# A change to a kernel

A Trainium2 kernel in raw Bass. Each change is traced through the code before it is run; then its result is given, and at the end why.

## The inputs

From the reference program:

~~~python
kernel_name = 'mk_conv_seq_d2_conv_nchw256_r2_99af2b'
~~~

The reference program's inputs, by name, type and shape:

~~~text
x: float32 [16, 128, 32, 32]
L0_conv_conv_w: float32 [128, 128]
L0_conv_bn_gamma: float32 [128]
L0_conv_bn_beta: float32 [128]
L0_conv_convW_w: float32 [128, 256, 3, 3]
L0_conv_convW_b: float32 [128]
L0_conv_bnW_gamma: float32 [128]
L0_conv_bnW_beta: float32 [128]
L1_conv_W: float32 [128, 128]
L1_conv_b: float32 [128]
~~~

## The kernel

This version passes the check below. Lines that stand in the diff are not repeated here, as marked.

~~~python
# ... lines 1 to 7 stand in the diff
    ACT = mybir.ActivationFunctionType
    IMAGES, CH, H, W = x.shape
    PIX = H * W
    HALF = PIX // 2
    BANDS = 4
    BAND = PIX // BANDS
    BANK = 512
    BH, BW = H // 2, W // 2
    TAPS = 9
    PITCH = W + 1
    SPLIT = (H + 2) * PITCH + 1
    COLS = H * PITCH + 1
    ROWS = H + 1
    EPS = 1e-5
# ... lines 22 to 27 stand in the diff
    with ctx:
        def sb(name, shape, dt=fp32):
            return ctx.enter_context(nc.sbuf_tensor(name, shape, dt))
        def sem(name):
            return ctx.enter_context(nc.semaphore(name))
        def at(ap, off, dims):
            return bass.AP(ap.tensor, ap.offset + off, [list(ap.ap[0])] + [list(d) for d in dims])
        y = sb("y", [CH, (IMAGES * ROWS + 1) * W])
        z = sb("z", [CH, IMAGES, PIX])
        x_hi = [sb(f"x_hi{k}", [CH, SPLIT], fp32r) for k in range(2)]
        x_lo = [sb(f"x_lo{k}", [CH, SPLIT], fp32r) for k in range(2)]
        r_hi = [sb(f"r_hi{k}", [CH, SPLIT], fp32r) for k in range(2)]
        r_lo = [sb(f"r_lo{k}", [CH, SPLIT], fp32r) for k in range(2)]
        w3_hi = sb("w3_hi", [CH, 2 * TAPS * CH], fp32r)
# ... lines 42 to 63 stand in the diff
        w2_in = sem("w2_in")
# ... lines 65 to 78 stand in the diff
        bands_normed = sem("bands_normed")
        r_made = sem("r_made")
        x_hi_set = sem("x_hi_set")
        r_hi_set = sem("r_hi_set")
        x_split = sem("x_split")
# ... lines 84 to 93 stand in the diff
        out_sent = sem("out_sent")
        def slot(n):
            return y[:, bass.ds(n * (ROWS * W) + W, PIX)]
        def zslot(n):
            return z[:, n, :] if isinstance(n, int) else z[:, bass.ds(n, 1), :].rearrange("p a q -> p (a q)")
        def inner(t):
            return at(t[:, :], PITCH + 1, [[PITCH, H], [1, W]])
        def rows(ap):
# ... lines 102 to 112 stand in the diff
                    sp.wait_ge(x_in[k], g * 16)
                    n = g * XQ + k
                    sp.dma_start(slot(n), x_img[:, bass.ds(n, 1), :]).then_inc(x_in[k], 16)
            with sp.Fori(0, IMAGES) as n:
                sp.wait_ge(out_ready, n + 1)
                sp.dma_start(out_img[:, bass.ds(n, 1), :], slot(n)).then_inc(out_sent, 16)
# ... lines 119 to 209 stand in the diff
                    ins = nc.scalar.activation(zb[:, b * BAND:(b + 1) * BAND], zb[:, b * BAND:(b + 1) * BAND],
                                               ACT.Relu, bias=bn1[:, 5, b:b + 1], scale=bn1[:, 4, b:b + 1])
                ins.then_inc(bands_normed, 1)
            def split_r(n, k):
# ... lines 214 to 246 stand in the diff
            def after(base, back=0):
                dve.wait_ge(dve_done, base + (count[0] - back))
# ... lines 249 to 307 stand in the diff
            after(0)
            V.tensor_scalar(bn1[:, 0, :], mv1[:, :, 1], EPS, None, ALU.add).then_inc(var1_ready, 1)
            def newton(out_r, t, v, s):
                chain(out_r, s, op=V.reciprocal)
                chain(t, out_r, out_r, ALU.mult, op=V.tensor_tensor)
                chain(t, t, v, ALU.mult, op=V.tensor_tensor)
                chain(t, t, -0.5, 1.5, ALU.mult, ALU.add, op=V.tensor_scalar)
                chain(out_r, out_r, t, ALU.mult, op=V.tensor_tensor)
            dve.wait_ge(var1_ready, 1)
            dve.wait_ge(sd1_ready, 1)
            newton(bn1[:, 2, :], bn1[:, 3, :], bn1[:, 0, :], bn1[:, 1, :])
            chain(bn1[:, 4, :], bn1[:, 2, :], g1, 0.5, ALU.mult, ALU.mult, op=V.tensor_scalar)
# ... lines 320 to 385 stand in the diff
                step(V.tensor_tensor(p1, pair(col_mid, 0), pair(col_mid, 1), ALU.min))
                after(base, 1)
                step(V.tensor_tensor(p2, pair(col_mid, 0), pair(col_mid, 1), ALU.max))
                after(base)
# ... lines 390 to 446 stand in the diff
    from concourse.bass_utils import run_bass_kernel_spmd
    nc = bacc.Bacc("TRN2", target_bir_lowering=False, num_devices=1)
    w3 = np.asarray(inputs["L0_conv_convW_w"])
    o, i = w3.shape[:2]
    half = i // 2
    w3_t = w3.reshape(o, 2, half, 9).transpose(2, 1, 3, 0).reshape(half, 18, o)
    arrays = {
        "x": inputs["x"],
        "w1_t": np.asarray(inputs["L0_conv_conv_w"]).T,
        "gamma1": inputs["L0_conv_bn_gamma"],
        "beta1": inputs["L0_conv_bn_beta"],
        "w3_t": w3_t,
# ... lines 459 to 465 stand in the diff
    arrays = {k: np.ascontiguousarray(v) for k, v in arrays.items()}
    aps = [nc.dram_tensor(k, v.shape, mybir.dt.from_np(v.dtype), kind="ExternalInput").ap() for k, v in arrays.items()]
    shape = arrays["x"].shape
    out = nc.dram_tensor("out", shape, mybir.dt.float32, kind="ExternalOutput").ap()
    wavelet_conv_median_kernel(nc, *aps, out)
    r = run_bass_kernel_spmd(nc, [arrays], core_ids=[0])
    return r.results[0]["out"]
~~~

## The check

Each version is built for the chip and then run in the instruction-level simulator with its race detector on. The run must end, and the outputs must be finite and agree with the reference within bounds. A version can fail by a data race, a semaphore race, a deadlock, NaN or inf, wrong values, a read of memory that it has not written, or a refusal by the build. The simulator fills memory that was never written with NaN and refuses most reads of bytes that still belong to an earlier tile.

## Change 1, to the kernel above

~~~diff
--- before.py
+++ after.py
@@ -1,7 +1,7 @@
 import concourse.bass as bass
 from concourse import mybir
 from contextlib import ExitStack
-def wavelet_conv_median_kernel(nc, x, w1_t, gamma1, beta1, w3_t, bias3, gamma3, beta3, gamma3_row, w2_t, bias2, out):
+def wavelet_conv_median_kernel(nc, x, w1_t, gamma1, beta1, w3_t, bias3, gamma3, beta3, w2_t, bias2, out):
     fp32 = mybir.dt.float32
     fp32r = mybir.dt.float32r
     ALU = mybir.AluOpType
@@ -22,6 +22,8 @@
     LOW = -1.0e30
     XQ = 4
     PAIRS = IMAGES // 2
+    LEAD = 4
+    ACT_SHARE = 3
     x_img = x.rearrange("n c h w -> c n (h w)")
     out_img = out.rearrange("n c h w -> c n (h w)")
     ctx = ExitStack()
@@ -42,22 +44,26 @@
         w3_lo = sb("w3_lo", [CH, 2 * TAPS * CH], fp32r)
         w1 = sb("w1", [CH, CH])
         w2 = sb("w2", [CH, CH])
-        scratch = sb("scratch", [CH, 2 * PIX + 3 * COLS])
-        tmp1 = scratch[:, 0:PIX]
-        tmp2 = scratch[:, PIX:2 * PIX]
-        col_lo, col_mid, col_hi = (scratch[:, 2 * PIX + k * COLS:2 * PIX + (k + 1) * COLS] for k in range(3))
-        w3_raw = scratch[:, 2 * PIX:2 * PIX + 2 * TAPS * CH]
-        sgn_row = scratch[:, 2 * PIX + 2 * TAPS * CH:2 * PIX + 2 * TAPS * CH + CH]
+        sorted_cols = sb("sorted_cols", [CH, 3 * COLS])
+        col_lo, col_mid, col_hi = (sorted_cols[:, k * COLS:(k + 1) * COLS] for k in range(3))
+        row_pairs = [sorted_cols[:, k * PIX:(k + 1) * PIX] for k in range(2)]
+        odd_rows = [sorted_cols[:, 2 * PIX + k * HALF:2 * PIX + (k + 1) * HALF] for k in range(2)]
+        W3_SLOTS = -(-2 * TAPS * CH // PIX)
+        w3_raw = at(z[:, IMAGES - W3_SLOTS, :], 0, [[1, 2 * TAPS * CH]])
+        syn = sb("syn", [CH, PIX])
         vec = sb("vec", [CH, 6])
         g1, b1, cb3, g3, b3, cb2 = (vec[:, k:k + 1] for k in range(6))
         stats1 = sb("stats1", [CH, BANDS, PAIRS, 6])
-        stats3 = sb("stats3", [CH, 2 * IMAGES, 6])
         mv1 = sb("mv1", [CH, BANDS, 2])
-        mv3 = sb("mv3", [CH, 2])
         bn1 = sb("bn1", [CH, 6, BANDS])
+        y_sum = sb("y_sum", [CH, IMAGES + 1])
+        y_sq = sb("y_sq", [CH, IMAGES + 1])
+        neg_shift = sb("neg_shift", [CH, 1])
+        sgn = sb("sgn", [CH, 1])
         bn3 = sb("bn3", [CH, 12])
-        conv_ps = ctx.enter_context(nc.psum_tensor("conv_ps", [CH, 2, 2, BANK], fp32))
-        one_ps = ctx.enter_context(nc.psum_tensor("one_ps", [CH, 2, 2, BANK], fp32))
+        conv_ps = ctx.enter_context(nc.psum_tensor("conv_ps", [CH, 2, PIX], fp32))
+        one_ps = ctx.enter_context(nc.psum_tensor("one_ps", [CH, 2, PIX], fp32))
+        tmp1, tmp2 = one_ps[:, 0, :], one_ps[:, 1, :]
         x_in = [sem(f"x_in{k}") for k in range(XQ)]
         vec_in = sem("vec_in")
         w1_in = sem("w1_in")
@@ -65,14 +71,17 @@
         w3_in = sem("w3_in")
         pads_set = sem("pads_set")
         w1_halved = sem("w1_halved")
-        bands_split = sem("bands_split")
         z_made = sem("z_made")
-        z_kept = sem("z_kept")
+        odd_kept = sem("odd_kept")
+        rows_split = sem("rows_split")
+        bands_made = sem("bands_made")
         dve_done = sem("dve_done")
+        pool_passed = sem("pool_passed")
         act_passed = sem("act_passed")
-        w3_signed = sem("w3_signed")
+        syn_half = sem("syn_half")
         w3_hi_set = sem("w3_hi_set")
         w3_ready = sem("w3_ready")
+        sgn_ready = sem("sgn_ready")
         var1_ready = sem("var1_ready")
         sd1_ready = sem("sd1_ready")
         bn1_ready = sem("bn1_ready")
@@ -84,10 +93,14 @@
         r_split = sem("r_split")
         conv_done = sem("conv_done")
         y_kept = sem("y_kept")
+        shift_set = sem("shift_set")
+        squares_summed = sem("squares_summed")
+        med_made = sem("med_made")
         var3_ready = sem("var3_ready")
         sd3_ready = sem("sd3_ready")
         bn3_ready = sem("bn3_ready")
         med_normed = sem("med_normed")
+        x1_made = sem("x1_made")
         med_ready = sem("med_ready")
         mix_done = sem("mix_done")
         out_ready = sem("out_ready")
@@ -102,11 +115,16 @@
             return ap.rearrange("p (h w) -> p h w", w=W)
         def fl(t):
             return t.bitcast(fp32)
+        def even_rows(ap):
+            return at(ap, 0, [[2 * W, BH], [1, W]])
+        def other_rows(ap):
+            return at(ap, W, [[2 * W, BH], [1, W]])
         block = ctx.enter_context(nc.Block())
         @block.sync
         def _(sp):
+            sp.dma_start(slot(0), x_img[:, 0, :]).then_inc(x_in[0], 16)
             sp.dma_start(w1[:, :], w1_t).then_inc(w1_in, 16)
-            for n in range(XQ):
+            for n in range(1, XQ):
                 sp.dma_start(slot(n), x_img[:, n, :]).then_inc(x_in[n], 16)
             with sp.Fori(1, IMAGES // XQ) as g:
                 for k in range(XQ):
@@ -119,91 +137,160 @@
             sp.wait_ge(out_sent, 16 * IMAGES)
         @block.gpsimd
         def _(pool):
+            G = nc.gpsimd
+            def passed(s, value):
+                pool.wait_ge(s, value)
+                pool.sem_inc(pool_passed, 1)
             for t in x_hi + x_lo + r_hi + r_lo:
                 f = fl(t[:, :])
-                nc.gpsimd.memset(f[:, 0:PITCH + 1], 0.0)
-                nc.gpsimd.memset(at(f, 2 * PITCH, [[PITCH, H - 1]]), 0.0)
-                nc.gpsimd.memset(f[:, (H + 1) * PITCH:SPLIT], 0.0)
-            nc.gpsimd.memset(at(y[:, :], 0, [[ROWS * W, IMAGES + 1], [1, W]]), LOW).then_inc(pads_set, 1)
+                G.memset(f[:, 0:PITCH + 1], 0.0)
+                G.memset(at(f, 2 * PITCH, [[PITCH, H - 1]]), 0.0)
+                G.memset(f[:, (H + 1) * PITCH:SPLIT], 0.0)
+            G.memset(at(y[:, :], 0, [[ROWS * W, IMAGES + 1], [1, W]]), LOW).then_inc(pads_set, 1)
+            def analyse_columns(n, k):
+                passed(rows_split, n + 1)
+                even = at(row_pairs[k], 0, [[HALF, 2], [2, BAND]])
+                odd = at(row_pairs[k], 1, [[HALF, 2], [2, BAND]])
+                G.tensor_tensor(at(zslot(n), 0, [[BAND, 2], [1, BAND]]), even, odd, ALU.add)
+                G.tensor_tensor(at(zslot(n), HALF, [[BAND, 2], [1, BAND]]), even, odd, ALU.subtract).then_inc(bands_made, 1)
+            for n in range(4):
+                analyse_columns(n, n % 2)
+            pool.wait_ge(w3_ready, 2)
+            with pool.Fori(2, PAIRS) as p:
+                for k in range(2):
+                    analyse_columns(p * 2 + k, k)
+            def prepare(n, k):
+                passed(bands_normed, n + 1)
+                zb = zslot(n)
+                a_h = at(zb, 0, [[BAND, 2], [1, BAND]])
+                v_d = at(zb, HALF, [[BAND, 2], [1, BAND]])
+                G.tensor_tensor(at(syn[:, :], 0, [[HALF, 2], [2, BAND]]), a_h, v_d, ALU.add)
+                G.tensor_tensor(at(syn[:, :], 1, [[HALF, 2], [2, BAND]]), a_h, v_d, ALU.subtract).then_inc(syn_half, 1)
+                passed(syn_half, n - 1)
+                low, high = rows(syn[:, 0:HALF]), rows(syn[:, HALF:PIX])
+                G.tensor_tensor(even_rows(zb), low, high, ALU.add)
+                G.tensor_tensor(other_rows(zb), low, high, ALU.subtract).then_inc(r_made, 1)
+                passed(x_hi_set, n + 1)
+                G.tensor_tensor(inner(x_lo[k]), rows(slot(n)), fl(inner(x_hi[k])), ALU.subtract).then_inc(x_split, 1)
+                passed(r_hi_set, n + 1)
+                G.tensor_tensor(inner(r_lo[k]), rows(zslot(n)), fl(inner(r_hi[k])), ALU.subtract).then_inc(r_split, 1)
+            pool.wait_ge(r_made, 2)
+            with pool.Fori(1, PAIRS) as p:
+                for k in range(2):
+                    prepare(p * 2 + k, k)
             for n in range(IMAGES):
                 pool.wait_ge(med_normed, n + 1)
-                nc.gpsimd.memset(at(zslot(n), 0, [[(H - 1) * W, 2], [W - 1, 2]]), 0.0).then_inc(med_ready, 1)
+                G.memset(at(zslot(n), 0, [[(H - 1) * W, 2], [W - 1, 2]]), 0.0).then_inc(med_ready, 1)
         @block.tensor
         def _(pe):
-            def bands_through_w1(n, k, reuse):
-                pe.wait_ge(bands_split, n + 1)
-                if reuse:
-                    pe.wait_ge(z_kept, n - 1)
+            def banks(ps, k, b):
+                return ps[:, k, b * BANK:(b + 1) * BANK]
+            def through_w1(n):
+                pe.wait_ge(x_in[n % XQ], 16 * (n // XQ + 1))
+                if n >= 2:
+                    pe.wait_ge(rows_split, n - 1)
                 for b in range(2):
-                    mm = nc.tensor.matmul(one_ps[:, k, b, :], w1[:, :], zslot(n)[:, b * BANK:(b + 1) * BANK], start=True, stop=True)
+                    mm = nc.tensor.matmul(banks(one_ps, n % 2, b), w1[:, :], slot(n)[:, b * BANK:(b + 1) * BANK],
+                                          start=True, stop=True)
                 mm.then_inc(z_made, 1)
+            PARTS = ((w3_lo, 0), (w3_hi, 0), (w3_hi, 1))
+            def conv_tap(k, half, parts, tap, bs):
+                dy, dx = tap // 3, tap % 3
+                col = (half * TAPS + tap) * CH
+                for i, (wt, part) in enumerate(PARTS):
+                    for b in bs:
+                        rhs = at(parts[part][:, :], (b * (H // 2) + dy) * PITCH + dx, [[PITCH, H // 2], [1, W]])
+                        mm = nc.tensor.matmul(banks(conv_ps, k, b), wt[:, col:col + CH], rhs,
+                                              start=half == 1 and tap == 0 and i == 0,
+                                              stop=half == 0 and tap == TAPS - 1 and i == 2)
+                return mm
+            def conv_x(k, bs=(0, 1)):
+                for tap in range(TAPS):
+                    conv_tap(k, 1, (x_hi[k], x_lo[k]), tap, bs)
+            def conv_r(k, bs=(0, 1)):
+                for tap in range(TAPS):
+                    mm = conv_tap(k, 0, (r_hi[k], r_lo[k]), tap, bs)
+                mm.then_inc(conv_done, 1)
+            taps = [(n, tap) for n in range(2) for tap in range(TAPS)]
             pe.wait_ge(w1_halved, 1)
-            for n in range(2):
-                bands_through_w1(n, n, False)
-            with pe.Fori(1, PAIRS) as p:
-                for k in range(2):
-                    bands_through_w1(p * 2 + k, k, True)
-            def conv_half(k, half, hi, lo, first, last):
-                for tap in range(TAPS):
-                    dy, dx = tap // 3, tap % 3
-                    col = (half * TAPS + tap) * CH
-                    for i, (wt, src) in enumerate(((w3_lo, hi), (w3_hi, hi), (w3_hi, lo))):
-                        for b in range(2):
-                            rhs = at(src[:, :], (b * (H // 2) + dy) * PITCH + dx, [[PITCH, H // 2], [1, W]])
-                            mm = nc.tensor.matmul(conv_ps[:, k, b, :], wt[:, col:col + CH], rhs,
-                                                  start=first and tap == 0 and i == 0,
-                                                  stop=last and tap == TAPS - 1 and i == 2)
-                return mm
-            def conv_x(n, k):
-                pe.wait_ge(x_split, n + 1)
-                conv_half(k, 1, x_hi[k], x_lo[k], True, False)
-            def conv_r(n, k):
-                pe.wait_ge(r_split, n + 1)
-                conv_half(k, 0, r_hi[k], r_lo[k], False, True).then_inc(conv_done, 1)
-            pe.wait_ge(w3_ready, 1)
-            pe.wait_ge(pads_set, 1)
-            for n in range(2):
-                conv_x(n, n)
-            for n in range(2):
-                conv_r(n, n)
-            with pe.Fori(1, PAIRS) as p:
+            for n in range(IMAGES):
+                through_w1(n)
+                if n == LEAD:
+                    pe.wait_ge(pads_set, 1)
+                    pe.wait_ge(w3_ready, 1)
+                    pe.wait_ge(x_split, 2)
+                if n >= LEAD:
+                    k, tap = taps.pop(0)
+                    conv_tap(k, 1, (x_hi[k], x_lo[k]), tap, (0, 1))
+            for k, tap in taps:
+                conv_tap(k, 1, (x_hi[k], x_lo[k]), tap, (0, 1))
+            pe.wait_ge(w3_ready, 2)
+            for k in range(2):
+                pe.wait_ge(r_split, k + 1)
+                conv_r(k)
+            with pe.Fori(1, PAIRS - 1) as p:
                 for k in range(2):
                     n = p * 2 + k
-                    pe.wait_ge(y_kept, n - 1)
-                    conv_x(n, k)
-                    conv_r(n, k)
-            def mix(n, k, reuse):
+                    pe.wait_ge(squares_summed, n - 1)
+                    pe.wait_ge(x_split, n + 1)
+                    conv_x(k)
+                    pe.wait_ge(r_split, n + 1)
+                    conv_r(k)
+            n = IMAGES - 2
+            pe.wait_ge(squares_summed, n - 1)
+            pe.wait_ge(x_split, n + 1)
+            conv_x(0)
+            pe.wait_ge(r_split, n + 1)
+            conv_r(0)
+            pe.wait_ge(squares_summed, n)
+            pe.wait_ge(x_split, n + 2)
+            pe.wait_ge(r_split, n + 2)
+            for b in range(2):
+                conv_x(1, (b,))
+                conv_r(1, (b,))
+            def mix(n, k):
                 pe.wait_ge(med_ready, n + 1)
-                if reuse:
-                    pe.wait_ge(out_ready, n - 1)
                 for b in range(2):
-                    mm = nc.tensor.matmul(one_ps[:, k, b, :], w2[:, :], zslot(n)[:, b * BANK:(b + 1) * BANK], start=True, stop=True)
+                    mm = nc.tensor.matmul(banks(conv_ps, k, b), w2[:, :], zslot(n)[:, b * BANK:(b + 1) * BANK], start=True, stop=True)
                 mm.then_inc(mix_done, 1)
             pe.wait_ge(w2_in, 16)
-            for n in range(2):
-                mix(n, n, False)
+            pe.wait_ge(squares_summed, IMAGES + 1)
+            for n in range(2):
+                mix(n, n)
             with pe.Fori(1, PAIRS) as p:
                 for k in range(2):
-                    mix(p * 2 + k, k, True)
+                    pe.wait_ge(out_ready, p * 2 + k - 1)
+                    mix(p * 2 + k, k)
         @block.scalar
         def _(act):
+            act.dma_start(w3_raw, w3_t.rearrange("c t o -> c (t o)")).then_inc(w3_in, 16)
             for k, v in enumerate((gamma1, beta1, bias3, gamma3, beta3, bias2)):
                 act.dma_start(vec[:, k:k + 1], v.rearrange("(c a) -> c a", a=1)).then_inc(vec_in, 16)
-            act.dma_start(sgn_row, gamma3_row.partition_broadcast(CH)).then_inc(vec_in, 16)
-            act.dma_start(w3_raw, w3_t.rearrange("c t o -> c (t o)")).then_inc(w3_in, 16)
             act.dma_start(w2[:, :], w2_t).then_inc(w2_in, 16)
             act.wait_ge(w1_in, 16)
             nc.scalar.mul(w1[:, :], w1[:, :], 0.5).then_inc(w1_halved, 1)
-            def keep_z(n, k):
-                act.wait_ge(z_made, n + 1)
-                nc.scalar.activation(zslot(n), one_ps[:, k, :, :].rearrange("p a b -> p (a b)"), ACT.Identity).then_inc(z_kept, 1)
-            with act.Fori(0, PAIRS) as p:
-                for k in range(2):
-                    keep_z(p * 2 + k, k)
-            act.wait_ge(w3_signed, 1)
-            nc.scalar.activation(w3_hi[:, :], w3_raw, ACT.Identity).then_inc(w3_hi_set, 1)
             def split_x(n, k):
                 nc.scalar.activation(inner(x_hi[k]), rows(slot(n)), ACT.Identity).then_inc(x_hi_set, 1)
+            def split_w3(half):
+                c = half * TAPS * CH
+                nc.scalar.activation(w3_hi[:, c:c + TAPS * CH], w3_raw[:, c:c + TAPS * CH], ACT.Identity).then_inc(w3_hi_set, 1)
+            def keep_odd(n, k):
+                act.wait_ge(z_made, n + 1)
+                nc.scalar.activation(rows(odd_rows[k]), other_rows(one_ps[:, k, :]), ACT.Identity).then_inc(odd_kept, 1)
+            keep_odd(0, 0)
+            keep_odd(1, 1)
+            act.wait_ge(pads_set, 1)
+            for n in range(2):
+                split_x(n, n)
+            act.wait_ge(w3_in, 16)
+            for n in range(2):
+                act.wait_ge(rows_split, n + 1)
+                keep_odd(n + 2, n)
+                split_w3(1 - n)
+            with act.Fori(2, PAIRS) as p:
+                for k in range(2):
+                    act.wait_ge(rows_split, p * 2 + k - 1)
+                    keep_odd(p * 2 + k, k)
             def norm_bands(n):
                 zb = zslot(n)
                 for b in range(BANDS):
@@ -214,33 +301,51 @@
                 act.wait_ge(r_made, n + 1)
                 act.sem_inc(act_passed, 1)
                 nc.scalar.activation(inner(r_hi[k]), rows(zslot(n)), ACT.Identity).then_inc(r_hi_set, 1)
-            act.wait_ge(pads_set, 1)
-            for n in range(2):
-                split_x(n, n)
             act.wait_ge(var1_ready, 1)
             nc.scalar.sqrt(bn1[:, 1, :], bn1[:, 0, :]).then_inc(sd1_ready, 1)
             act.wait_ge(bn1_ready, 1)
-            for n in range(2):
-                norm_bands(n)
-            for n in range(2):
-                split_r(n, n)
-            def keep_y(n, k):
-                act.wait_ge(conv_done, n + 1)
-                nc.scalar.activation(slot(n), conv_ps[:, k, :, :].rearrange("p a b -> p (a b)"), ACT.Identity).then_inc(y_kept, 1)
-            with act.Fori(0, PAIRS - 1) as p:
-                for k in range(2):
-                    n = p * 2 + k
-                    norm_bands(n + 2)
-                    keep_y(n, k)
-                    split_x(n + 2, k)
-                    split_r(n + 2, k)
-            for k in range(2):
-                keep_y(IMAGES - 2 + k, k)
+            norm_bands(0)
+            split_r(0, 0)
+            norm_bands(1)
+            split_r(1, 1)
+            def keep_y(k, count, dst, src, s):
+                act.wait_ge(conv_done, count)
+                nc.scalar.activation(dst, src, ACT.Identity, scale=sgn[:, :], accum_out=s).then_inc(y_kept, 1)
+            def square_y(src, s):
+                nc.scalar.activation(src, src, ACT.Square, bias=neg_shift[:, :], scale=sgn[:, :], accum_out=s).then_inc(squares_summed, 1)
+            def image(n, k, first=False):
+                norm_bands(n + 2)
+                keep_y(k, n + 1, slot(n), conv_ps[:, k, :], y_sum[:, bass.ds(n, 1)])
+                split_x(n + 2, k)
+                if first:
+                    act.wait_ge(y_kept, 1)
+                    nc.scalar.mul(neg_shift[:, :], y_sum[:, 0:1], -1.0 / PIX).then_inc(shift_set, 1)
+                    act.wait_ge(shift_set, 1)
+                square_y(conv_ps[:, k, :], y_sq[:, bass.ds(n, 1)])
+                split_r(n + 2, k)
+            act.wait_ge(sgn_ready, 1)
+            image(0, 0, True)
+            image(1, 1)
+            with act.Fori(1, PAIRS - 1) as p:
+                for k in range(2):
+                    image(p * 2 + k, k)
+            n = IMAGES - 2
+            keep_y(0, n + 1, slot(n), conv_ps[:, 0, :], y_sum[:, n:n + 1])
+            square_y(conv_ps[:, 0, :], y_sq[:, n:n + 1])
+            for b in range(2):
+                half = slice(b * BANK, (b + 1) * BANK)
+                keep_y(1, n + 2 + b, slot(n + 1)[:, half], conv_ps[:, 1, half], y_sum[:, n + 1 + b:n + 2 + b])
+                square_y(conv_ps[:, 1, half], y_sq[:, n + 1 + b:n + 2 + b])
             act.wait_ge(var3_ready, 1)
             nc.scalar.sqrt(bn3[:, 1:2], bn3[:, 0:1]).then_inc(sd3_ready, 1)
             act.wait_ge(bn3_ready, 1)
-            with act.Fori(0, IMAGES) as n:
-                nc.scalar.activation(zslot(n), zslot(n), ACT.Relu, bias=bn3[:, 7:8], scale=bn3[:, 5:6]).then_inc(med_normed, 1)
+            with act.Fori(0, IMAGES // 4) as g:
+                for k in range(4):
+                    n = g * 4 + k
+                    act.wait_ge(med_made, n + 1)
+                    nc.scalar.activation(zslot(n), zslot(n), ACT.Relu, bias=bn3[:, 7:8], scale=bn3[:, 5:6]).then_inc(med_normed, 1)
+                    if k < ACT_SHARE:
+                        nc.scalar.activation(slot(n), slot(n), ACT.Identity, bias=bn3[:, 10:11], scale=bn3[:, 5:6]).then_inc(x1_made, 1)
         @block.vector
         def _(dve):
             count = [0]
@@ -249,59 +354,45 @@
             def step(ins):
                 count[0] += 1
                 ins.then_inc(dve_done, 1)
-            V = nc.vector
-            def analyse(n, tmp, base, first):
-                xs = slot(n)
-                zb = zslot(n)
-                even = at(xs, 0, [[2 * W, BH], [1, W]])
-                odd = at(xs, W, [[2 * W, BH], [1, W]])
-                step(V.tensor_tensor(rows(tmp[:, 0:HALF]), even, odd, ALU.add))
-                step(V.tensor_tensor(rows(tmp[:, HALF:PIX]), even, odd, ALU.subtract))
-                after(base)
-                te = at(tmp, 0, [[HALF, 2], [2, BAND]])
-                to = at(tmp, 1, [[HALF, 2], [2, BAND]])
-                step(V.tensor_tensor(at(zb, 0, [[BAND, 2], [1, BAND]]), te, to, ALU.add))
-                count[0] += 1
-                V.tensor_tensor(at(zb, HALF, [[BAND, 2], [1, BAND]]), te, to, ALU.subtract).then_inc(bands_split, 1)
-                count[0] -= 1
-            def z_stats(p):
-                dve.wait_ge(z_kept, 2 * p + 2)
-                zz = at(z[:, 0, :], 0, [[1, 1]])
-                for b in range(BANDS):
-                    src = at(z[:, bass.ds(2 * p, 2), :].rearrange("c a q -> c (a q)"), b * BAND, [[PIX, 2], [1, BAND]])
-                    step(V.bn_stats(stats1[:, b, bass.ds(p, 1), :].rearrange("c a s -> c (a s)"), src))
-            for n in range(XQ):
-                dve.wait_ge(x_in[n], 16)
-                if n >= 1:
-                    after(0)
-                analyse(n, (tmp1, tmp2)[n % 2], 0, n == 0)
-            start = count[0]
-            with dve.Fori(1, IMAGES // XQ) as g:
-                count[0] = 0
-                for k in range(XQ):
-                    dve.wait_ge(x_in[k], g * 16 + 16)
-                    analyse(g * XQ + k, (tmp1, tmp2)[k % 2], (g - 1) * 20 + start, False)
-                for j in range(2):
-                    z_stats(g * 2 - 2 + j)
-                assert count[0] == 20
-            total = [start + 20 * (IMAGES // XQ - 1)]
-            count[0] = total[0]
             def chain(*args, op):
                 step(op(*args))
                 after(0)
-            dve.wait_ge(vec_in, 16 * 7)
-            chain(bn3[:, 2:3], g3, 0.0, None, ALU.is_lt, op=V.tensor_scalar)
-            chain(bn3[:, 2:3], bn3[:, 2:3], -2.0, 1.0, ALU.mult, ALU.add, op=V.tensor_scalar)
-            chain(sgn_row, sgn_row, 0.0, None, ALU.is_lt, op=V.tensor_scalar)
-            chain(sgn_row, sgn_row, -2.0, 1.0, ALU.mult, ALU.add, op=V.tensor_scalar)
-            dve.wait_ge(w3_in, 16)
-            V.tensor_tensor(at(w3_raw, 0, [[CH, 2 * TAPS], [1, CH]]), at(w3_raw, 0, [[CH, 2 * TAPS], [1, CH]]),
-                            at(sgn_row, 0, [[0, 2 * TAPS], [1, CH]]), ALU.mult).then_inc(w3_signed, 1)
-            dve.wait_ge(w3_hi_set, 1)
-            V.tensor_tensor(w3_lo[:, :], w3_raw, fl(w3_hi[:, :]), ALU.subtract).then_inc(w3_ready, 1)
-            dve.wait_ge(w3_ready, 1)
-            for j in range(2):
-                z_stats(PAIRS - 2 + j)
+            V = nc.vector
+            def analyse_rows(n, k):
+                dve.wait_ge(odd_kept, n + 1)
+                even = even_rows(one_ps[:, k, :])
+                V.tensor_tensor(rows(row_pairs[k][:, 0:HALF]), even, rows(odd_rows[k]), ALU.add)
+                V.tensor_tensor(rows(row_pairs[k][:, HALF:PIX]), even, rows(odd_rows[k]), ALU.subtract).then_inc(rows_split, 1)
+            def band_stats(p):
+                dve.wait_ge(bands_made, 2 * p + 2)
+                two = z[:, bass.ds(2 * p, 2), :].rearrange("c a q -> c (a q)")
+                for b in range(BANDS):
+                    ins = V.bn_stats(stats1[:, b, bass.ds(p, 1), :].rearrange("c a s -> c (a s)"),
+                                     at(two, b * BAND, [[PIX, 2], [1, BAND]]))
+                return ins
+            for n in range(2):
+                analyse_rows(n, n)
+            for n in range(2):
+                dve.wait_ge(x_hi_set, n + 1)
+                V.tensor_tensor(inner(x_lo[n]), rows(slot(n)), fl(inner(x_hi[n])), ALU.subtract).then_inc(x_split, 1)
+            for n in range(2):
+                dve.wait_ge(bands_made, n + 1)
+                analyse_rows(n + 2, n)
+                c = (1 - n) * TAPS * CH
+                dve.wait_ge(w3_hi_set, n + 1)
+                V.tensor_tensor(w3_lo[:, c:c + TAPS * CH], w3_raw[:, c:c + TAPS * CH], fl(w3_hi[:, c:c + TAPS * CH]),
+                                ALU.subtract).then_inc(w3_ready, 1)
+            band_stats(0)
+            with dve.Fori(2, PAIRS) as p:
+                for k in range(2):
+                    n = p * 2 + k
+                    dve.wait_ge(bands_made, n - 1)
+                    analyse_rows(n, k)
+                band_stats(p - 1)
+            dve.wait_ge(vec_in, 16 * 6)
+            chain(sgn[:, :], g3, 0.0, None, ALU.is_lt, op=V.tensor_scalar)
+            V.tensor_scalar(sgn[:, :], sgn[:, :], -2.0, 1.0, ALU.mult, ALU.add).then_inc(sgn_ready, 1)
+            step(band_stats(PAIRS - 1))
             after(0)
             for b in range(BANDS):
                 step(V.bn_aggr(mv1[:, b, :], stats1[:, b, :, :].rearrange("c a s -> c (a s)")))
@@ -320,66 +411,67 @@
             chain(bn1[:, 3, :], mv1[:, :, 0], bn1[:, 4, :], ALU.mult, op=V.tensor_tensor)
             chain(bn1[:, 2, 0:1], b1, 0.5, None, ALU.mult, op=V.tensor_scalar)
             V.tensor_scalar(bn1[:, 5, :], bn1[:, 3, :], -1.0, bn1[:, 2, 0:1], ALU.mult, ALU.add).then_inc(bn1_ready, 1)
-            def synthesise(n, base):
+            for t in (col_lo, col_mid, col_hi):
+                step(V.memset(at(t, 0, [[PITCH, H + 1]]), LOW))
+            def prepare(n, k):
                 zb = zslot(n)
                 a_h = at(zb, 0, [[BAND, 2], [1, BAND]])
                 v_d = at(zb, HALF, [[BAND, 2], [1, BAND]])
                 dve.wait_ge(bands_normed, n + 1)
-                step(V.tensor_tensor(at(tmp1, 0, [[HALF, 2], [2, BAND]]), a_h, v_d, ALU.add))
-                step(V.tensor_tensor(at(tmp1, 1, [[HALF, 2], [2, BAND]]), a_h, v_d, ALU.subtract))
-                after(base)
-                low, high = rows(tmp1[:, 0:HALF]), rows(tmp1[:, HALF:PIX])
-                step(V.tensor_tensor(at(zb, 0, [[2 * W, BH], [1, W]]), low, high, ALU.add))
-                V.tensor_tensor(at(zb, W, [[2 * W, BH], [1, W]]), low, high, ALU.subtract).then_inc(r_made, 1)
-            def prepare(n, k, base):
-                synthesise(n, base)
-                dve.wait_ge(x_hi_set, n + 1)
-                V.tensor_tensor(inner(x_lo[k]), rows(slot(n)), fl(inner(x_hi[k])), ALU.subtract).then_inc(x_split, 1)
+                step(V.tensor_tensor(at(syn[:, :], 0, [[HALF, 2], [2, BAND]]), a_h, v_d, ALU.add))
+                step(V.tensor_tensor(at(syn[:, :], 1, [[HALF, 2], [2, BAND]]), a_h, v_d, ALU.subtract))
+                after(0)
+                low, high = rows(syn[:, 0:HALF]), rows(syn[:, HALF:PIX])
+                step(V.tensor_tensor(even_rows(zb), low, high, ALU.add))
+                V.tensor_tensor(other_rows(zb), low, high, ALU.subtract).then_inc(r_made, 1)
                 dve.wait_ge(r_hi_set, n + 1)
-                V.tensor_tensor(inner(r_lo[k]), rows(zslot(n)), fl(inner(r_hi[k])), ALU.subtract).then_inc(r_split, 1)
-            def median(n, base):
-                top = y[:, bass.ds(n * (ROWS * W), (ROWS + 1) * W)]
-                dve.wait_ge(y_kept, n + 1)
-                for b in range(2):
-                    step(V.bn_stats(stats3[:, bass.ds(2 * n + b, 1), :].rearrange("c a s -> c (a s)"),
-                                    slot(n)[:, b * BANK:(b + 1) * BANK]))
-                even = at(top, W, [[2 * W, BH], [1, W]])
-                odd = at(top, 2 * W, [[2 * W, BH], [1, W]])
-                step(V.tensor_tensor(rows(tmp1[:, 0:HALF]), even, odd, ALU.min))
-                step(V.tensor_tensor(rows(tmp1[:, HALF:PIX]), even, odd, ALU.max))
-                third = at(top, 0, [[2 * W, BH], [3 * W, 2], [1, W]])
-                mn = at(tmp1, 0, [[W, BH], [0, 2], [1, W]])
-                mx = at(tmp1, HALF, [[W, BH], [0, 2], [1, W]])
+                V.tensor_tensor(inner(r_lo[k]), rows(zb), fl(inner(r_hi[k])), ALU.subtract).then_inc(r_split, 1)
+            for n in range(2):
+                prepare(n, n)
+            after(0)
+            def median(n, base, kept, pair0=0, pairs=BH):
+                r0, nr = 2 * pair0, 2 * pairs
+                top = y[:, bass.ds(n * (ROWS * W) + r0 * W, (nr + 2) * W)]
+                res = z[:, bass.ds(n, 1), :].rearrange("p a q -> p (a q)")
+                dve.wait_ge(y_kept, kept)
+                even = at(top, W, [[2 * W, pairs], [1, W]])
+                odd = at(top, 2 * W, [[2 * W, pairs], [1, W]])
+                third = at(top, 0, [[2 * W, pairs], [3 * W, 2], [1, W]])
+                def sorted_rows(off):
+                    return at(tmp1, off, [[W, pairs], [1, W]])
+                def twice(off):
+                    return at(tmp1, off, [[W, pairs], [0, 2], [1, W]])
                 def cols(t):
-                    return at(t, 1, [[2 * PITCH, BH], [PITCH, 2], [1, W]])
+                    return at(t, r0 * PITCH + 1, [[2 * PITCH, pairs], [PITCH, 2], [1, W]])
+                step(V.tensor_tensor(sorted_rows(0), even, odd, ALU.min))
+                step(V.tensor_tensor(sorted_rows(HALF), even, odd, ALU.max))
+                after(base, 1)
+                step(V.tensor_tensor(cols(col_mid), twice(0), third, ALU.max))
+                step(V.tensor_tensor(cols(col_lo), twice(0), third, ALU.min))
+                after(base, 2)
+                step(V.tensor_tensor(cols(col_hi), twice(HALF), third, ALU.max))
+                after(base, 2)
+                step(V.tensor_tensor(cols(col_mid), twice(HALF), cols(col_mid), ALU.min))
+                def pair(t, k):
+                    return at(t, r0 * PITCH + 1 + k, [[PITCH, nr], [2, BW]])
+                def outer(t):
+                    return at(t, r0 * PITCH, [[PITCH, nr], [2, BW], [3, 2]])
+                def both(off):
+                    return at(tmp1, off, [[BW, nr], [1, BW], [0, 2]])
+                def padded(t):
+                    return at(t, r0 * PITCH + 1, [[PITCH, nr], [2, BW], [1, 2]])
                 def body(t):
-                    return at(t, 1, [[PITCH, H], [1, W]])
-                mid = at(tmp2, 0, [[2 * W, BH], [W, 2], [1, W]])
-                after(base, 1)
-                step(V.tensor_tensor(mid, mn, third, ALU.max))
-                step(V.tensor_tensor(cols(col_lo), mn, third, ALU.min))
-                after(base, 2)
-                step(V.tensor_tensor(cols(col_hi), mx, third, ALU.max))
-                after(base, 2)
-                step(V.tensor_tensor(cols(col_mid), mid, mx, ALU.min))
-                def pair(t, k):
-                    return at(t, 1 + k, [[PITCH, H], [2, BW]])
-                def outer(t):
-                    return at(t, 0, [[PITCH, H], [2, BW], [3, 2]])
-                def both(off):
-                    return at(tmp1, off, [[BW, H], [1, BW], [0, 2]])
-                def dense(t):
-                    return at(t, 0, [[W, H], [2, BW], [1, 2]])
-                def padded(t):
-                    return at(t, 1, [[PITCH, H], [2, BW], [1, 2]])
-                p1 = at(tmp1, 0, [[BW, H], [1, BW]])
-                p2 = at(tmp1, HALF, [[BW, H], [1, BW]])
+                    return at(t, r0 * PITCH + 1, [[PITCH, nr], [1, W]])
+                p1 = at(tmp1, 0, [[BW, nr], [1, BW]])
+                p2 = at(tmp1, HALF, [[BW, nr], [1, BW]])
+                dense3 = at(tmp2, 0, [[W, nr], [2, BW], [1, 2]])
+                dense = at(tmp2, 0, [[W, nr], [1, W]])
                 after(base, 1)
                 step(V.tensor_tensor(p1, pair(col_lo, 0), pair(col_lo, 1), ALU.max))
                 after(base, 1)
                 step(V.tensor_tensor(p2, pair(col_hi, 0), pair(col_hi, 1), ALU.min))
                 after(base, 1)
-                step(V.tensor_tensor(dense(tmp2), both(0), outer(col_lo), ALU.max))
+                step(V.tensor_tensor(dense3, both(0), outer(col_lo), ALU.max))
                 after(base)
                 step(V.tensor_tensor(padded(col_lo), both(HALF), outer(col_hi), ALU.min))
                 after(base, 1)
@@ -390,57 +482,59 @@
                 step(V.tensor_tensor(padded(col_hi), both(HALF), outer(col_mid), ALU.min))
                 after(base)
                 step(V.tensor_tensor(padded(col_hi), both(0), padded(col_hi), ALU.max))
-                step(V.tensor_tensor(body(col_mid), rows(tmp2), body(col_lo), ALU.min))
+                step(V.tensor_tensor(body(col_mid), dense, body(col_lo), ALU.min))
                 after(base)
-                step(V.tensor_tensor(rows(tmp2), rows(tmp2), body(col_lo), ALU.max))
+                step(V.tensor_tensor(dense, dense, body(col_lo), ALU.max))
                 after(base)
-                step(V.tensor_tensor(rows(tmp2), rows(tmp2), body(col_hi), ALU.min))
+                step(V.tensor_tensor(dense, dense, body(col_hi), ALU.min))
                 after(base)
-                step(V.tensor_tensor(rows(zslot(n)), body(col_mid), rows(tmp2), ALU.max))
-            for n in range(2):
-                prepare(n, n, 0)
-                after(0)
-            for t in (col_lo, col_mid, col_hi):
-                step(V.memset(at(t, 0, [[PITCH, H + 1]]), LOW))
+                V.tensor_tensor(at(res, r0 * W, [[W, nr], [1, W]]), dense, body(col_mid), ALU.max).then_inc(med_made, 1)
+            MED_STEPS = 17
             dve.wait_ge(pads_set, 1)
-            start3 = count[0]
-            count[0] = 0
-            per_pair = 2 * (3 + 20)
-            with dve.Fori(0, PAIRS - 1) as p:
-                for k in range(2):
-                    n = p * 2 + k
-                    after(p * per_pair + start3)
-                    prepare(n + 2, k, p * per_pair + start3)
-                    after(p * per_pair + start3)
-                    median(n, p * per_pair + start3)
-            assert count[0] == per_pair, count[0]
-            count[0] = start3 + per_pair * (PAIRS - 1)
-            for n in range(IMAGES - 2, IMAGES):
-                median(n, 0)
-                after(0)
-            chain(mv3[:, :], stats3[:, :, :].rearrange("c a s -> c (a s)"), op=V.bn_aggr)
-            V.tensor_scalar(bn3[:, 0:1], mv3[:, 1:2], EPS, None, ALU.add).then_inc(var3_ready, 1)
+            start = count[0]
+            with dve.Fori(0, IMAGES - 1) as n:
+                count[0] = 0
+                median(n, n * MED_STEPS + start, n + 1)
+                assert count[0] == MED_STEPS
+                dve.wait_ge(med_made, n + 1)
+            count[0] = start + MED_STEPS * (IMAGES - 1)
+            last = IMAGES - 1
+            TOP = BH // 2 - 1
+            median(last, 0, last + 1, 0, TOP)
+            after(0)
+            dve.wait_ge(squares_summed, IMAGES + 1)
+            step(V.reduce_sum(bn3[:, 2:3], y_sum[:, :], axis=mybir.AxisListType.X))
+            chain(bn3[:, 3:4], y_sq[:, :], mybir.AxisListType.X, op=V.reduce_sum)
+            N = IMAGES * PIX
+            chain(bn3[:, 2:3], bn3[:, 2:3], 1.0 / N, None, ALU.mult, op=V.tensor_scalar)
+            chain(bn3[:, 4:5], bn3[:, 2:3], neg_shift[:, :], ALU.add, op=V.tensor_tensor)
+            chain(bn3[:, 4:5], bn3[:, 4:5], bn3[:, 4:5], ALU.mult, op=V.tensor_tensor)
+            chain(bn3[:, 3:4], bn3[:, 3:4], 1.0 / N, EPS, ALU.mult, ALU.add, op=V.tensor_scalar)
+            V.tensor_tensor(bn3[:, 0:1], bn3[:, 3:4], bn3[:, 4:5], ALU.subtract).then_inc(var3_ready, 1)
             dve.wait_ge(var3_ready, 1)
-            sgn = bn3[:, 2:3]
-            chain(bn3[:, 8:9], g3, sgn, None, ALU.mult, op=V.tensor_scalar)
-            chain(bn3[:, 9:10], cb3, sgn, None, ALU.mult, op=V.tensor_scalar)
-            chain(bn3[:, 6:7], mv3[:, 0:1], bn3[:, 9:10], ALU.add, op=V.tensor_tensor)
+            chain(bn3[:, 8:9], g3, sgn[:, :], ALU.mult, op=V.tensor_tensor)
+            chain(bn3[:, 9:10], cb3, sgn[:, :], ALU.mult, op=V.tensor_tensor)
+            chain(bn3[:, 6:7], bn3[:, 2:3], bn3[:, 9:10], ALU.add, op=V.tensor_tensor)
+            chain(bn3[:, 6:7], bn3[:, 9:10], bn3[:, 6:7], ALU.subtract, op=V.tensor_tensor)
             dve.wait_ge(sd3_ready, 1)
             newton(bn3[:, 3:4], bn3[:, 4:5], bn3[:, 0:1], bn3[:, 1:2])
             chain(bn3[:, 5:6], bn3[:, 3:4], bn3[:, 8:9], ALU.mult, op=V.tensor_tensor)
-            chain(bn3[:, 6:7], bn3[:, 9:10], bn3[:, 6:7], ALU.subtract, op=V.tensor_tensor)
             chain(bn3[:, 6:7], bn3[:, 6:7], bn3[:, 5:6], ALU.mult, op=V.tensor_tensor)
             chain(bn3[:, 7:8], bn3[:, 6:7], b3, ALU.add, op=V.tensor_tensor)
-            step(V.tensor_tensor(bn3[:, 10:11], bn3[:, 7:8], cb2, ALU.add))
-            dve.wait_ge(dve_done, count[0])
-            V.tensor_copy(bn3[:, 11:12], bn3[:, 10:11]).then_inc(bn3_ready, 1)
-            start4 = count[0]
-            with dve.Fori(0, IMAGES) as n:
-                V.tensor_scalar(slot(n), slot(n), bn3[:, 5:6], bn3[:, 10:11], ALU.mult, ALU.add).then_inc(dve_done, 1)
-                dve.wait_ge(dve_done, n + (start4 + 1))
-                dve.wait_ge(mix_done, n + 1)
-                V.scalar_tensor_tensor(slot(n), slot(n), cb2, at(one_ps[:, 0, 0, :], (n % 2) * (2 * BANK), [[1, PIX]]),
-                                       ALU.max, ALU.add).then_inc(out_ready, 1)
+            V.tensor_tensor(bn3[:, 10:11], bn3[:, 7:8], cb2, ALU.add).then_inc(bn3_ready, 1)
+            median(last, 0, last + 2, TOP, BH - TOP)
+            dve.wait_ge(bn3_ready, 1)
+            start = count[0]
+            with dve.Fori(0, IMAGES // 4) as g:
+                for k in range(4):
+                    n = g * 4 + k
+                    if k >= ACT_SHARE:
+                        V.tensor_scalar(slot(n), slot(n), bn3[:, 5:6], bn3[:, 10:11], ALU.mult, ALU.add).then_inc(dve_done, 1)
+                        dve.wait_ge(dve_done, g * (4 - ACT_SHARE) + (start + 1 + k - ACT_SHARE))
+                    else:
+                        dve.wait_ge(x1_made, g * ACT_SHARE + (k + 1))
+                    dve.wait_ge(mix_done, n + 1)
+                    V.scalar_tensor_tensor(slot(n), slot(n), cb2, conv_ps[:, k % 2, :], ALU.max, ALU.add).then_inc(out_ready, 1)
 def kernel(**inputs):
     import numpy as np
     import concourse.bacc as bacc
@@ -459,7 +553,6 @@
         "bias3": inputs["L0_conv_convW_b"],
         "gamma3": inputs["L0_conv_bnW_gamma"],
         "beta3": inputs["L0_conv_bnW_beta"],
-        "gamma3_row": np.asarray(inputs["L0_conv_bnW_gamma"]).reshape(1, o),
         "w2_t": np.asarray(inputs["L1_conv_W"]).T,
         "bias2": inputs["L1_conv_b"],
     }
~~~

### Trace

1. The diff in order.
   - Signature and constants: `gamma3_row` goes; `LEAD = 4` and `ACT_SHARE = 3` arrive.
   - Buffers: `scratch` becomes `sorted_cols` (with `row_pairs` and `odd_rows` inside it) plus `syn`. `w3_raw` moves into the last z slots, `tmp1`/`tmp2` into `one_ps`, and `y_sum`, `y_sq`, `neg_shift`, `sgn` are new.
   - Semaphores: `odd_kept`, `rows_split`, `bands_made`, `syn_half`, `shift_set`, `squares_summed`, `med_made`, `x1_made` and others are new.
   - Sync: image 0 is loaded before w1.
   - GpSimd: column analysis, and `prepare` for images 2 and up.
   - PE: w1 is applied to x; conv taps are interleaved; the last image goes bank by bank; `mix` uses `conv_ps`.
   - ACT: odd rows, halved w3 split, sums and squares, part of the final affine.
   - DVE: row analysis, `prepare` for 0 and 1, median through PSUM, split last median, new statistics.

2. Space and aliases. With 32x32 images, COLS = 32*33+1 = 1057. `sorted_cols` holds 3171 floats, and `odd_rows` end at 2048+1024 = 3072, inside it. `scratch` was 2048+3171 floats; the new pair is 3171+1024, so SBUF shrinks. PSUM is 4+4 banks, which fills it exactly. `W3_SLOTS` is -((-2304)//1024) = 3. Can the column analysis overwrite `w3_raw` early? Images 0 to 3 go first, and later ones follow `pool.wait_ge(w3_ready, 2)`, whose second increment is on the last DVE read of `w3_raw`. Closed, for IMAGES of at least 8.

3. PSUM operands. The Trainium skill's PSUM page allows a VectorE instruction one tensor input from PSUM. `analyse_rows` takes `even` from PSUM and `odd_rows` from SBUF. In the median, `twice`, `both` and `dense` are PSUM, and each is paired with `third`, `outer(...)`, `body(...)` or `padded(...)` in SBUF. `p1` and `p2` are outputs from SBUF pairs. The final `scalar_tensor_tensor` has one PSUM input. All GpSimd operands (`row_pairs`, z, `syn`, `x_lo`, `r_lo`, y) are SBUF. Legal.

4. Row and column analysis. Image 0: PE, `z_made` 1, ACT `odd_kept` 1, DVE `rows_split` 1, pool `bands_made` 1. Image 2: PE waits `rows_split` 1, ACT waits `rows_split` 1 before rewriting `odd_rows[0]`, DVE waits `bands_made` 1 before rewriting `row_pairs[0]`. Image 5: PE waits 4, ACT `p*2+k-1` = 4, DVE `n-1` = 4, all covering image 3. ACT reads `one_ps` before DVE reads the same banks, because of `odd_kept`. No collision.

5. Could PE deadlock at LEAD? After image 4 it waits for `w3_ready` 1 and `x_split` 2. DVE makes both once ACT has done `split_x` and `split_w3(1)`, which need only `z_made` 3 and `w3_in`. DVE then needs `odd_kept` 4, which needs `z_made` 4, already issued. No cycle. `taps` has 18 entries; SBUF room for y and z limits IMAGES to about 20, hence at most 16 pops.

6. Convolution accumulation. `start` fires on the first x tap per bank and `stop` on the last r tap; `through_w1` works in other banks. Later `conv_x(k)` waits `squares_summed` n-1, which follows both ACT accesses of that slot. For the last image, PE fills bank 0, raises `conv_done`, then fills bank 1 while ACT reads bank 0. The counts IMAGES and IMAGES+1 match `keep_y(1, n + 2 + b, ...)`, and the columns reach index IMAGES of IMAGES+1.

7. Shared semaphores: which are raised by two engines? `r_made`, `x_split` and `r_split`, by DVE for images 0 and 1 and by pool from image 2. For `r_made`, pool has `pool.wait_ge(r_made, 2)`. DVE's two `x_split` increments stand ahead of its `r_made` instructions, so that wait orders them too.

8. `r_split`: must DVE's second increment precede pool's first? DVE runs `prepare(1, 1)`: `r_made` 2, then `dve.wait_ge(r_hi_set, 2)`, then `r_lo[1]` with `r_split`. Pool's increment for image 2 waits for `bands_normed` 3, `syn_half` 1, `x_hi_set` 3 and `r_hi_set` 3. ACT reaches `r_hi_set` 3 after `split_r(1, 1)`, `norm_bands(2)`, `keep_y` with `conv_done` 1, `split_x(2)`, the square and `r_made` 3. `conv_done` 1 comes from `conv_r(0)`, which needed `r_split` 1.
   None of these needs DVE's second `r_split`. Nothing blocks that schedule: DVE stalls after `r_hi_set` 2, while PE, ACT and pool carry image 0 through and pool raises `r_split` to 2. Then PE's `pe.wait_ge(r_split, 2)` for `conv_r(1)` is met by pool's increment, with `r_lo[1]` unwritten. So different increments can meet that wait. In usual timing DVE is far ahead, since pool's path includes a whole convolution, so values stay right; the order is simply not enforced.

9. Statistics. `y_sum[:, 0:1]` times -1/PIX becomes `neg_shift` after `y_kept` 1. DVE reads `squares_summed` IMAGES+1 before the reductions. The variance is the shifted second moment plus EPS less the squared mean difference, which is consistent. `sgn` is ready before ACT uses it.

10. Median counts. The printed and kept steps add up to 17 plus the `med_made` instruction, matching `MED_STEPS`. The loop covers IMAGES-1 images and leaves `med_made` at IMAGES-1. The last image is done twice: pairs 0 to 6 (rows 0 to 13) and then pairs 7 to 15 (rows 14 to 31). Row 14, read below pair 6, is in bank 0 and so covered by `kept` = IMAGES.

11. Does ACT wait for both halves? Each call ends in `.then_inc(med_made, 1)`, so the top half brings IMAGES and the bottom half IMAGES+1. ACT at n = IMAGES-1 waits `med_made` n+1 = IMAGES, met by the top half. It then rewrites all of `zslot(n)`, while the bottom half, issued after `bn3_ready`, writes rows 14 to 31. ACT waits on nothing else from DVE after `bn3_ready`. This is a second unordered pair, over z, though ACT passes IMAGES-1 images first and normally arrives later.

12. Final loop. For k = 0 to 2 DVE waits `x1_made` g*3+k+1; for k = 3 it waits `dve_done` g+start+1. `mix` reuses `conv_ps` after `out_ready` n-1. These close.

13. Weighing. Two orders are missing: the shared `r_split` count (step 8) and the split median's `med_made` count (step 11). Both usually give correct values, so failure depends on the detector judging order rather than timing. The `r_split` pair is met first, at image 2, well before the tail. The forecast is a semaphore race on `r_split`, with the z race as the next candidate.

Verdict before the run: it fails with a semaphore race (chance of passing: 33 in 100).

### Result

The version failed with a semaphore race.

~~~text
SemaphoreRace: Pool (I-294) increments semaphore 129:r_split from 2 to 3 and is not ordered after PE (I-604)'s wait for it >= 2, which can be met by DVE (I-1647) (incremented it to 2) and also by this update: on hardware the wait may pass after either.
~~~

## Trying a fix

Step 8 found it: Pool (I-294) is `prepare` for image 2 raising `r_split` to 3, PE (I-604) is `conv_r(1)`'s wait for 2, DVE (I-1647) its second increment. Pool must first wait for `r_split` 2. Step 11's `med_made` slip is mended too.

~~~diff
--- before.py
+++ after.py
@@ -176,4 +176,5 @@
                 G.tensor_tensor(inner(r_lo[k]), rows(zslot(n)), fl(inner(r_hi[k])), ALU.subtract).then_inc(r_split, 1)
             pool.wait_ge(r_made, 2)
+            pool.wait_ge(r_split, 2)
             with pool.Fori(1, PAIRS) as p:
                 for k in range(2):
@@ -489,5 +490,9 @@
                 step(V.tensor_tensor(dense, dense, body(col_hi), ALU.min))
                 after(base)
-                V.tensor_tensor(at(res, r0 * W, [[W, nr], [1, W]]), dense, body(col_mid), ALU.max).then_inc(med_made, 1)
+                final = V.tensor_tensor(at(res, r0 * W, [[W, nr], [1, W]]), dense, body(col_mid), ALU.max)
+                if pair0 + pairs < BH:
+                    step(final)
+                else:
+                    final.then_inc(med_made, 1)
             MED_STEPS = 17
             dve.wait_ge(pads_set, 1)
~~~

Pool's increments now follow both DVE increments, which need nothing from pool's image 2, so no cycle arises. The top half counts in `dve_done` instead, so `med_made` reaches IMAGES only after the bottom half; full medians still count 17 steps, and `start` is read afterwards. The main remaining risk is another race in this large change, hidden so far by the first report. Chance of passing: 76 in 100.

The patched version passed the check.

The run confirms that the patched version passes the simulator's check; it was not run on a chip. The `r_split` hunk cures the reported fault, and gives up only Pool starting image 2 before DVE's `r_lo[1]` subtract ends. A wait inside `prepare`, just before `r_lo`, would keep that overlap. No run tested either hunk alone, so the `med_made` hunk is not proven.

## Why change 1 failed

An increment that a wait did not count is safe when it is ordered after that wait or after the increments that the wait counted. The message supplies the case that is neither. Before the change DVE alone raised `r_split`. The code held no other order, so a chip could let PE read `r_lo[1]` before its interior is written, if DVE lagged through `conv_r(0)`; actual harm is unclear (not run).

The trace in hindsight. The forecast was right, and step 8 decided it with the same pair and direction as the message.

Step 5 is false twice. "need only `z_made` 3 and `w3_in`" omits `act.wait_ge(pads_set, 1)` and `act.wait_ge(rows_split, n + 1)`; both can be met, so no deadlock follows. "about 20" is too high: with 32x32 images and 128 channels the printed buffers leave room for 16 images, so 12 pops. Step 3's list of SBUF partners leaves out `cols(col_mid)`, which is paired with `twice(HALF)`; it is in SBUF too, so the finding stands. Its list of GpSimd operands leaves out `x_hi` and `r_hi`, which Pool reads in `prepare`; both are SBUF tensors as well.

Step 7 closed `x_split` on Pool's wait for `r_made` 2 together with DVE's queue order. Another closure is that Pool's increment needs `x_hi_set` 3, hence `conv_done` 1, which PE raises after its `x_split` 2 wait.

Step 13's "usually give correct values" is a guess. Step 11's second fault stands in the code of the failing version, though no run showed it.

To carry over. When a change splits the increments of one semaphore between two engines, take each wait that the first engine's increments must meet, and check that the second engine's first increment is ordered after that wait or after the increments that it counts. A wait for the first engine's last increment is one way to get this.
